# A change to a kernel

A Trainium2 kernel in raw Bass. Each change is traced through the code before it is run; then its result is given, and at the end why.

## The inputs

From the reference program:

~~~python
kernel_name = 'mk_gnn_resnorm_d4_gnn_r64_7ea764'
~~~

The reference program's inputs, by name, type and shape:

~~~text
x: float32 [50000, 96]
src: int32 [25000]
dst: int32 [25000]
edge_attr_17: float32 [25000, 17]
L0_gnn_W1: float32 [96, 17]
L0_gnn_b1: float32 [96]
L0_gnn_W2: float32 [96, 96]
L0_gnn_b2: float32 [96]
L0_gnn_Ws: float32 [96, 96]
L0_gnn_bs: float32 [96]
L0_gnn_Wn: float32 [96, 96]
L0_gnn_bn: float32 [96]
L3_gnn_W1: float32 [96, 96]
L3_gnn_b1: float32 [96]
L3_gnn_W2: float32 [96, 96]
L3_gnn_b2: float32 [96]
L3_gnn_prelu_a: float32 [96]
~~~

## The kernel

This version passes the check below. Parts that the changes do not touch are left out, as marked.

~~~python
from contextlib import ExitStack
import concourse.bass as bass
import numpy as np
from concourse import mybir
fp32 = mybir.dt.float32
bf16 = mybir.dt.bfloat16
i32 = mybir.dt.int32
ALU = mybir.AluOpType
ACT = mybir.ActivationFunctionType
AXX = mybir.AxisListType.X
N, E, D, ED = 50000, 25000, 96, 17
P = 128
EP = P - 1
U = 8
H = U // 2
NI = -(-(-(-E // EP)) // U)
NT = NI * U
# ... lines 18 to 20 left out
REST = E - FULL * EP
PAD = 65000.0
BIG = 1 << 20
TROWS = P * NT
LO = 256
HP = 98
NODES = HP * 2 * LO
MAGIC = 12582912.0
MF = 8
F_IN, F_OUT, F_DEND, F_SSTART, F_L2, F_L1 = range(6)
R_KEY, R_COL, R_W, R_L1, R_TGT = range(5)
NP_ = 125
NJ = N // NP_
J = 8
NG = NJ // J
ZROWS = LO
# ... lines 37 to 40 left out
def hold(eng, sem, value, turns):
    eng.wait_ge(sem, value)
    eng.sem_inc(turns, 1)
class Signal:
    def __init__(self, sem, first):
        self.sem, self.at = sem, first
class Chain:
    def __init__(self, eng, sem):
        self.eng, self.sem, self.n = eng, sem, 0
# ... lines 50 to 53 left out
class Program:
    def __init__(self, nc, ctx, ins, out):
        self.nc, self.ctx, self.i, self.out = nc, ctx, ins, out
        self.turns = self.sem("turns_pool")
        self.turns_act = self.sem("turns_act")
        self.turns_dve = self.sem("turns_dve")
        self.turns_sp = self.sem("turns_sp")
# ... lines 61 to 63 left out
    def sem(self, name):
        return self.ctx.enter_context(self.nc.semaphore(name))
    def shared(self, name, dma=False, pool_dma=False):
        if name not in self.counters:
            self.counters[name] = Signal(self.sem(name), 0 if pool_dma else 16 if dma else 1)
            if not pool_dma:
                self.fresh.append(self.counters[name])
        return self.counters[name]
    def start(self, eng):
        for s in self.fresh:
            eng.sem_inc(s.sem, s.at)
        self.fresh = []
    def dram(self, name, shape, dt=fp32):
        return self.nc.dram_tensor(name, shape, dt).ap()
    def build(self):
        nc, ctx = self.nc, self.ctx
        def sb(name, shape, dt=fp32):
            return ctx.enter_context(nc.sbuf_tensor(name, shape, dt))
        self.bank = [ctx.enter_context(nc.psum_tensor(f"bank{b}", [P, 512], fp32)) for b in range(8)]
        self.ident = sb("ident", [P, P])
        self.src_i = sb("src_i", [P, NT], i32)
        self.dst_i = sb("dst_i", [P, NT], i32)
# ... lines 86 to 95 left out
        self.l1 = [sb(f"l1_{k}", [P, NT], i32) for k in range(2)]
# ... lines 97 to 99 left out
        self.brow_d = self.dram("brow_d", [NT, P])
        self.brow_s = self.dram("brow_s", [NT, P])
        self.srow = self.dram("srow", [NT, P])
        self.hrow = self.dram("hrow", [NT, P])
        self.meta = self.dram("meta", [NODES, MF])
        self.rec = self.dram("rec", [TROWS, MF])
        self.agg_d = self.dram("agg_d", [N, D])
        self.agg_s = self.dram("agg_s", [N, D])
        self.x1 = self.dram("x1", [N, D])
        self.tab1 = self.dram("tab1", [2 * TROWS + ZROWS, D])
        self.tab2 = self.dram("tab2", [2 * TROWS + N, D])
        self.xp = self.dram("xp", [P, NT * D])
        self.x3 = self.dram("x3", [N, D])
        self.z1 = self.dram("z1", [N, D])
# ... lines 114 to 151 stand in the diff
            self.passes("l3a", "plain", self.z1)
            self.dense("d3")
            self.passes("l3b", "plain", self.z2)
        self.dense("d4")
    def load_edges(self):
        nc, i = self.nc, self.i
        with ExitStack() as s:
            def tmp(name, shape, dt=fp32):
                return s.enter_context(nc.sbuf_tensor(name, shape, dt))
# ... lines 161 to 171 left out
            def _(pool):
                nc.gpsimd.memset(self.ident[:, :], 0.0).then_inc(identity, 1)
                pool.wait_ge(identity, 1)
                nc.gpsimd.affine_select(out=self.ident[:, :], in_=self.ident[:, :], compare_op=ALU.not_equal, fill=1.0,
                                        base=0, pattern=[[-1, P]], channel_multiplier=1).then_inc(identity, 1)
# ... lines 177 to 222 left out
            def _(pe):
                pe.wait_ge(identity, 2)
                pe.wait_ge(made, 1)
                for k in range(2):
                    for c in range(2):
                        nc.tensor.transpose(self.bank[2 * k + c][:, 0:CH], rowf[k][:, c, :],
                                            self.ident[0:CH, 0:CH]).then_inc(turned, 1)
# ... lines 230 to 232 left out
            def tmp(name, shape, dt=fp32):
                return s.enter_context(nc.sbuf_tensor(name, shape, dt))
# ... lines 235 to 261 left out
            def steps(eng, body):
                body(0, 0)
                with eng.Fori(0, (NI - 3) // 2) as k:
                    body(k * 2 + 1, 1)
                    body(k * 2 + 2, 0)
                body(NI - 2, 1)
                body(NI - 1, 0)
# ... lines 269 to 282 left out
                def body(n, b):
                    for u in range(U):
                        hold(pool, rounded.sem, rounded.at + n * U + (u + 1), self.turns)
                        if not (isinstance(n, int) and n * U + u < 2):
                            hold(pool, looked.sem, looked.at + n * U + (u - 1), self.turns)
                        nc.gpsimd.tensor_sub(fine[u % 2][:, :], snap[u % 2][:, :], coarse[u % 2][:, :]
                                             ).then_inc(split.sem, 1)
# ... lines 290 to 298 left out
                def body(n, b):
                    if not (isinstance(n, int) and n == 0):
                        sp.wait_ge(nears.sem, nears.at + n * U)
                        sp.sem_inc(self.turns_sp, 1)
                    if not (isinstance(n, int) and n == NI - 1):
                        load(n + 1, 1 - b)
# ... lines 305 to 424 left out
            def tmp(name, shape, dt=fp32):
                return s.enter_context(nc.sbuf_tensor(name, shape, dt))
# ... lines 427 to 450 left out
            def _(pe):
                for k in range(2):
                    pe.wait_ge(totals, k + 1)
                    nc.tensor.matmul(self.bank[2 + k][0:HP, 0:1], tri[:, :], cum[:, M - 1:M], start=True,
                                     stop=True).then_inc(offs, 1)
# ... lines 456 to 489 left out
            def _(sp):
                sp.wait_ge(made, 1)
                sp.dma_start(self.meta.rearrange("(p m) f -> p (m f)", p=HP),
                             record[:, :, :].rearrange("p m f -> p (m f)")).then_inc(stored, 16)
                sp.dma_start(self.dinv_n.rearrange("(p m) f -> p (m f)", p=HP), dinv[:, :]).then_inc(stored, 16)
                sp.wait_ge(stored, 32)
    def gather_rows(self, name, table, index, width, to, copy=None, clear=()):
# ... lines 497 to 537 left out
            def _(dve):
                if clear:
                    nc.vector.memset(zero[:, :], 0.0).then_inc(blank, 1)
                dve.sem_inc(moved.sem, 2)
                with dve.Fori(0, NI) as n:
                    for h in range(2):
                        for u in range(h * H, (h + 1) * H):
                            hold(dve, filled[u].sem, filled[u].at + n * 16 + 16, self.turns_dve)
                        nc.vector.tensor_copy(to[:, bass.ds((n * U + h * H) * width, H * width)],
                                              self.G[:, h * H * width:(h + 1) * H * width]).then_inc(moved.sem, 1)
            if copy is not None:
                @block.sync
                def _(sp):
                    sp.wait_ge(moved.sem, moved.at + 2 * NI + 2)
                    sp.dma_start(copy, to[:, :]).then_inc(stored.sem, 16)
                    sp.wait_ge(stored.sem, stored.at + 16)
        for u in range(U):
            filled[u].at += 16 * NI
        picked.at += 2 * NI
# ... lines 557 to 562 stand in the diff
            def tmp(name, shape, dt=fp32):
                return s.enter_context(nc.sbuf_tensor(name, shape, dt))
            valid, rank, a, b, c, edge = (tmp(n, [P, NT]) for n in ("valid", "rank", "wa", "wb", "wc", "edge"))
            record, blank = tmp("edge_record", [P, NT, MF]), tmp("blank_record", [P, NT, MF])
            row = tmp("record_row", [P, NT], i32)
            ring = tmp("record_ring", [P, U * MF])
            ms = self.ms[:, :].rearrange("p (t f) -> p t f", f=MF)
            md = self.md[:, :].rearrange("p (t f) -> p t f", f=MF)
# ... lines 571 to 576 left out
            def _(act):
                act.wait_ge(roots, 1)
                for x in (a, b, c):
                    nc.scalar.activation(x[:, :], x[:, :], ACT.Sqrt).then_inc(rooted, 1)
            @block.sync
            def _(sp):
# ... lines 583 to 588 stand in the diff
                link = Chain(dve, chain)
                link(v.memset(blank[:, :, :], 0.0))
# ... lines 591 to 642 left out
                with dve.Fori(1, NI) as n:
                    for h in range(2):
                        hold(dve, sent[h].sem, sent[h].at + n * 16 * H, self.turns_dve)
# ... lines 646 to 652 stand in the diff
                with pool.Fori(0, NI) as n:
                    for h in range(2):
# ... lines 655 to 658 left out
                        for u in range(h * H, (h + 1) * H):
                            nc.gpsimd.indirect_dma_start(
                                out=self.rec, out_offset=bass.IndirectOffsetOnAxis(ap=self.cur[:, u:u + 1], axis=0),
                                in_=ring[:, u * MF:(u + 1) * MF], in_offset=None, bounds_check=TROWS - 1,
# ... lines 663 to 669 stand in the diff
                return s.enter_context(nc.sbuf_tensor(name, shape, dt))
            got = tmp("records", [P, NT, MF])
            step = tmp("record_step", [P, NT])
            rowb = tmp("rowb_s", [CH, 2, P])
            landed, keyed, turned, made, stored, chain = (self.sem(f"order_{n}") for n in
# ... lines 675 to 680 stand in the diff
                sp.wait_ge(made, 1)
                sp.dma_start(self.brow_s.rearrange("(c p) q -> p c q", c=2), rowb[:, :, :]).then_inc(stored, 16)
                sp.wait_ge(stored, 16)
            @block.vector
            def _(dve):
# ... lines 686 to 703 left out
                dve.sem_inc(made, 1)
            @block.tensor
            def _(pe):
                pe.wait_ge(keyed, 1)
# ... lines 708 to 820 stand in the diff
        tables = {"power": self.tab1, "smooth": self.tab2}.get(mode)
        table_at = N if mode == "smooth" else 0
        first = {"mul": self.i["x"], "plain": table, "power": self.x1,
# ... lines 824 to 829 left out
        update, smooth = mode == "power", mode == "smooth"
# ... lines 831 to 834 left out
        landed = [self.shared(f"pass_landed{h}", True) for h in range(2)]
# ... lines 836 to 839 left out
        O, G = self.O, self.G
        U, H, NI = UP, UP // 2, NT // UP
        main, carry = self.bank[0:H], self.bank[H:H + 2]
        HD = H * D
# ... lines 844 to 852 left out
        def at_cols(start, size):
            return slice(start, start + size) if isinstance(start, int) else bass.ds(start, size)
        with ExitStack() as s:
            def tmp(n, shape, dt=fp32):
                return s.enter_context(nc.sbuf_tensor(f"{name}_{n}", shape, dt))
# ... lines 858 to 1095 left out
        gated.at += tiles * (mode == "mul")
        linked.at += 1 + 2 * smooth
        selfed.at += tiles * smooth
        for h in range(2):
            updated[h].at += K * NI * update
# ... lines 1101 to 1107 stand in the diff
        R4 = 4
        x2 = self.tab2[0:N, :]
        first = {"d0": i["x"], "d1": self.x1, "d2": x2, "d3": self.z1, "d4": self.z2}[kind]
        agg = self.agg_s if kind == "d1" else self.agg_d
        norm_to = {"d0": self.x1, "d1": x2, "d2": self.x3, "d4": self.out}.get(kind)
# ... lines 1113 to 1126 stand in the diff
        rows = lambda t: t.rearrange("(p j) d -> p (j d)", p=NP_)
        LMAX = 8
        def run(eng, parts):
            def turn(it, j):
# ... lines 1131 to 1142 left out
        with ExitStack() as s:
            def tmp(n, shape, dt=fp32):
                return s.enter_context(nc.sbuf_tensor(f"{kind}_{n}", shape, dt))
            X, A, Rr = tmp("X", [NP_, B * W]), tmp("A", [NP_, B * W]), tmp("R", [NP_, B * W])
            if normed:
                C, Q = tmp("C", [NP_, B * W]), tmp("Q", [NP_, B * W])
# ... lines 1149 to 1164 left out
            def v2(x, b):
                return x[:, b * W:(b + 1) * W]
            def v3(x, b):
                return v2(x, b).rearrange("p (j d) -> p j d", d=D)
# ... lines 1169 to 1172 left out
            def data(sg, g, b, m=1):
                return sg.at + (g - b) * (16 // B) * m + 16 * m
            def before(sg, g, b, m=1):
                return sg.at + (g - b) * (16 // B) * m
            if True:
                def load(g, b):
                    eng = nc.sync
                    hold(eng, read.sem, read.at + g + 1, self.turns_sp)
# ... lines 1181 to 1188 stand in the diff
                    cols = bass.ds(g * W, W) if not isinstance(g, int) else slice(g * W, (g + 1) * W)
                    eng.dma_start(rows(norm_to)[:, cols], v2(C, b)).then_inc(stored[b].sem, 16)
                def store_z(g, b):
                    eng = nc.sync
                    hold(eng, kept.sem, kept.at + g * 2 + 2 + 4, self.turns_sp)
                    cols = bass.ds(g * W, W) if not isinstance(g, int) else slice(g * W, (g + 1) * W)
# ... lines 1195 to 1197 left out
            def _(sp):
                n = 0
                with nc.allow_non_contiguous_dma(reason="weights are transposed once"):
# ... lines 1201 to 1213 left out
                    if conv:
                        weight(dinv[:, :], self.dinv_n[0:N, :].rearrange("(p j) a -> p (j a)", p=NP_))
                        weight(bias[:, :], i["c1" if kind == "d3" else "c2"].partition_broadcast(NP_))
# ... lines 1217 to 1224 stand in the diff
                for b in range(B):
                    groups = len(range(b, NG, B))
                    if normed:
                        sp.wait_ge(stored[b].sem, stored[b].at + 16 * groups)
                    if product_to is not None:
                        sp.wait_ge(zstored[b].sem, zstored[b].at + 16 * groups)
            mm_from = {"d0": 2, "d2": 7, "d3": 4}.get(kind)
            @block.tensor
            def _(pe):
# ... lines 1234 to 1238 left out
                def turn(g, b):
                    if kind == "d0":
                        pe.wait_ge(landed[b].sem, data(landed[b], g, b, 2))
                        sources = (X, A)
                    elif kind == "d2":
                        pe.wait_ge(divided.sem, divided.at + g + 1 + B)
                        sources = (C,)
                    else:
                        pe.wait_ge(active.sem, active.at + g + 1)
# ... lines 1248 to 1255 stand in the diff
                                                           src[:, c0:c0 + D], self.ident[0:NP_, 0:NP_])
                            last.then_inc(turned.sem, 1)
# ... lines 1258 to 1270 stand in the diff
                            if kind == "d0":
                                nc.tensor.matmul(o, xt[:, r:r + NP_], wa[:, :], start=True, stop=False)
                                last = nc.tensor.matmul(o, at_[:, r:r + NP_], wb[:, :], start=False, stop=True)
# ... lines 1274 to 1289 stand in the diff
                                                 ).then_inc(copied.sem, 1)
                            k += 1
                def square(g, b):
# ... lines 1293 to 1295 left out
                def root(g, b):
# ... lines 1297 to 1303 left out
                def keep(g, b):
                    b2 = b % 2
                    act.wait_ge(product.sem, product.at + g + 1 + 2)
                    act.wait_ge(zstored[b].sem, before(zstored[b], g, b))
                    for half in range(2):
# ... lines 1309 to 1319 stand in the diff
                    parts.append((mm_from, copy))
# ... lines 1321 to 1326 stand in the diff
                if kind == "d0":
                    nc.vector.memset(xt[D:D + 2, :], 1.0).then_inc(const.sem, 1)
                else:
                    dve.sem_inc(const.sem, 1)
                dve.sem_inc(read.sem, B)
                dve.sem_inc(spread.sem, B)
# ... lines 1333 to 1339 stand in the diff
                        done[0] += 1
                        ins.then_inc(inner.sem, 1)
                        dve.wait_ge(inner.sem, inner.at + g * steps + done[0])
# ... lines 1343 to 1355 left out
                    elif kind == "d1":
                        dve.wait_ge(scaled.sem, scaled.at + g + 1)
                        link(v.scalar_tensor_tensor(out=v2(Rr, b), in0=v2(X, b), scalar=1.0 + 0.1 / THETA,
                                                    in1=v2(A, b), op0=ALU.mult, op1=ALU.add))
                    elif kind == "d2":
# ... lines 1361 to 1383 stand in the diff
                def variance(g, b):
                    dve.wait_ge(squared.sem, squared.at + g + 1)
                    dve.wait_ge(rooted.sem, rooted.at + g + 1)
                    nc.vector.tensor_reduce(out=var[:, b * J:(b + 1) * J], in_=v3(Q, b), axis=AXX, op=ALU.add
                                            ).then_inc(spread.sem, 1)
                def invert(g, b):
# ... lines 1390 to 1408 stand in the diff
                        hold(pool, copied.sem, copied.at + g * 2 + 2, self.turns)
                    pool.wait_ge(summed.sem, summed.at + g + 1)
                    nc.gpsimd.tensor_tensor(out=v3(C, b), in0=v3(Rr, b), in1=per_row(mean, b), op=ALU.add
                                            ).then_inc(centred.sem, 1)
                def divide(g, b):
# ... lines 1414 to 1420 stand in the diff
        n_src = 2 if kind == "d0" else 1
# ... lines 1422 to 1428 stand in the diff
        copied.at += 2 * B + (2 * n_src * NG if mm_from is not None else 0)
        kept.at += 4 + 2 * NG * (product_to is not None)
        for sg in (summed, squared):
            sg.at += NG * normed
        for sg in (centred, divided):
            sg.at += (NG + B) * normed
        if mm_from is not None:
# ... lines 1436 to 1446 stand in the diff
    ins = dict(x=x, src=src, dst=dst, ea=edge_attr_17, W1=W1, b1=b1, W2=W2, b2=b2, Ws=Ws, bs=bs, Wn=Wn, bn=bn,
               V1=V1, c1=c1, V2=V2, c2=c2, prelu_a=prelu_a)
# ... lines 1449 to 1453 left out
def kernel(**inputs):
# ... lines 1455 to 1460 left out
    for name in _INS:
        a = _np.ascontiguousarray(inputs[name])
        arrays[f"in_{name}_dram"] = a
        args.append(nc.dram_tensor(f"in_{name}_dram", a.shape, _mybir.dt.from_np(a.dtype), kind="ExternalInput").ap())
    for i, (shape, dtype) in enumerate(_OUTS):
        dt = _mybir.dt.from_np(_np.dtype(dtype))
        args.append(nc.dram_tensor(f"out_{i}_dram", shape, dt, kind="ExternalOutput").ap())
# ... lines 1468 to 1470 left out
~~~

## The check

Each version is built for the chip and then run in the instruction-level simulator with its race detector on. The run must end, and the outputs must be finite and agree with the reference within bounds. A version can fail by a data race, a semaphore race, a deadlock, NaN or inf, wrong values, a read of memory that it has not written, or a refusal by the build. The simulator fills memory that was never written with NaN and refuses most reads of bytes that still belong to an earlier tile. The race detector takes semaphore waits and drains, with what follows from them, as order. Queue order serves between TensorE's matmuls and transposes, except in the row-tile case below; on another engine it does not order a compute instruction's write after an earlier compute instruction's read, whatever the distance. It also counts as data races, when nothing orders them, two engines on one PSUM bank and 32-partition quadrant, reads included; two matmuls from different row tiles of one tiling mode into one bank and quadrant; and two Pool instructions in which different Q7 cores both read or both write the same 16 partitions, the cores being counted from each operand's start partition. A wait on an engine's compute instruction covers its earlier compute instructions. Most reads of SBUF or PSUM bytes last written under another tensor's name are refused, padding included.

## Change 1, to the kernel above

~~~diff
--- before.py
+++ after.py
@@ -114,38 +114,33 @@
         self.z2 = self.dram("z2", [N, D])
         self.dinv_n = self.dram("dinv_n", [NODES, 1])
         with ExitStack() as s:
-            def tmp(name, shape, dt=fp32):
-                return s.enter_context(nc.sbuf_tensor(name, shape, dt))
-            self.src_f = tmp("src_f", [P, NT])
-            self.load_edges()
-            self.cnt = tmp("cnt", [P, NT])
-            self.ms = tmp("ms", [P, NT * MF])
-            self.md = tmp("md", [P, NT * MF])
-            self.count_edges()
-            self.gather_rows("ms", self.meta, self.src_i, MF, self.ms, clear=(
-                (self.agg_d, NP_), (self.agg_s, NP_), (self.tab1[2 * TROWS:2 * TROWS + ZROWS, :], P)))
-            self.gather_rows("md", self.meta, self.dst_i, MF, self.md, clear=(
-                (self.tab1[TROWS:2 * TROWS, :], P), (self.tab2[N:N + 2 * TROWS, :], P)))
-            self.edge_records()
-        self.load_records()
+            self.T = s.enter_context(nc.sbuf_tensor("T0", [P, NT * D], fp32))
+            with ExitStack() as s2:
+                def tmp(name, shape, dt=fp32):
+                    return s2.enter_context(nc.sbuf_tensor(name, shape, dt))
+                self.src_f = tmp("src_f", [P, NT])
+                self.load_edges()
+                self.cnt = tmp("cnt", [P, NT])
+                self.ms = tmp("ms", [P, NT * MF])
+                self.md = tmp("md", [P, NT * MF])
+                self.count_edges()
+                self.gather_rows("ms", self.meta, self.src_i, MF, self.ms, clear=(
+                    (self.agg_d, NP_), (self.agg_s, NP_), (self.tab1[2 * TROWS:2 * TROWS + ZROWS, :], P)))
+                self.gather_rows("md", self.meta, self.dst_i, MF, self.md, clear=(
+                    (self.tab1[TROWS:2 * TROWS, :], P), (self.tab2[N:N + 2 * TROWS, :], P)))
+                self.edge_records()
+            self.rows = s.enter_context(nc.sbuf_tensor("rows_l0", [P, NT * P], fp32))
+            self.load_records(self.brow_d)
+            self.passes("l0", "mul")
         with ExitStack() as s:
-            self.rows = s.enter_context(nc.sbuf_tensor("rows_l0", [P, NT * P], fp32))
-            self.T = s.enter_context(nc.sbuf_tensor("T0", [P, NT * D], fp32))
-            self.load_keys(self.brow_d)
-            self.edge_mlp()
-            self.passes("l0", "mul")
-        self.dense("d0")
-        with ExitStack() as s:
-            self.rows = s.enter_context(nc.sbuf_tensor("rows_l1", [P, NT * P], fp32))
-            self.T = s.enter_context(nc.sbuf_tensor("T1", [P, NT * D], fp32))
-            self.load_keys(self.brow_s)
-            self.passes("l1", "power")
-        self.dense("d1")
-        with ExitStack() as s:
-            self.rows = s.enter_context(nc.sbuf_tensor("rows_l2", [P, NT * P], fp32))
+            self.rows = s.enter_context(nc.sbuf_tensor("rows", [P, NT * P], fp32))
+            self.dense("d0", self.brow_s)
+            with ExitStack() as s2:
+                self.T = s2.enter_context(nc.sbuf_tensor("T1", [P, NT * D], fp32))
+                self.passes("l1", "power")
+            self.dense("d1", self.brow_d)
             with ExitStack() as s2:
                 self.T = s2.enter_context(nc.sbuf_tensor("T2", [P, NT * D], fp32))
-                self.load_keys(self.brow_d)
                 self.gather_rows("t2", self.tab2, self.dst_i, D, self.T, self.xp)
                 self.passes("l2", "smooth")
             self.dense("d2")
@@ -557,6 +552,100 @@
         moved.at += 2 * NI + 2
         stored.at += 16 * (copy is not None)
         cleared.at += 16 * clears
+    def edge_mlp(self, s, block):
+        nc, i = self.nc, self.i
+        def tmp(name, shape, dt=fp32):
+            return s.enter_context(nc.sbuf_tensor(name, shape, dt))
+        def at_cols(start, size):
+            return slice(start, start + size) if isinstance(start, int) else bass.ds(start, size)
+        C = ED + 1
+        w1 = tmp("w1a", [C, D])
+        w2 = tmp("w2a", [D + 1, D])
+        ea = tmp("ea", [P, 2, U * C])
+        eat = tmp("eat", [C, U * P])
+        hid = tmp("hid", [D + 1, U * P])
+        weights, blank, in0, in1 = (self.sem(f"mlp_{n}") for n in ("weights", "blank", "in0", "in1"))
+        turned, copied, hidden, rect, product, kept = (
+            self.shared(f"mlp_{n}") for n in ("turned", "copied", "hidden", "rect", "product", "kept"))
+        landed = (in0, in1)
+        of = i["ea"]
+        def steps(eng, body):
+            with eng.Fori(0, NI // 2) as k:
+                body(k * 2, 0)
+                body(k * 2 + 1, 1)
+            body(NI - 1, 0)
+        @block.sync
+        def _(sp):
+            self.start(sp)
+            with nc.allow_non_contiguous_dma(reason="weights are transposed once"):
+                sp.dma_start(w1[0:ED, :], i["W1"].rearrange("c k -> k c")).then_inc(weights, 16)
+                sp.dma_start(w1[ED:C, :], i["b1"].rearrange("(a c) -> a c", a=1)).then_inc(weights, 16)
+                sp.dma_start(w2[0:D, :], i["W2"].rearrange("c k -> k c")).then_inc(weights, 16)
+                sp.dma_start(w2[D:D + 1, :], i["b2"].rearrange("(a c) -> a c", a=1)).then_inc(weights, 16)
+                sp.wait_ge(blank, 2)
+                def body(n, b):
+                    v = ea[:, b, :].rearrange("p (t c) -> p t c", c=C)
+                    sp.wait_ge(turned.sem, turned.at + n * 2 + 2)
+                    if isinstance(n, int):
+                        first = n * U * EP
+                        full = (E - first) // EP
+                        sp.dma_start(v[1:P, 0:full, 0:ED], of[first:first + full * EP, :].rearrange(
+                            "(t q) c -> q t c", q=EP)).then_inc(landed[b], 16)
+                        sp.dma_start(v[1:REST + 1, full:full + 1, 0:ED], of[first + full * EP:E, :].rearrange(
+                            "(t q) c -> q t c", t=1)).then_inc(landed[b], 16)
+                    else:
+                        sp.dma_start(v[1:P, :, 0:ED], of[bass.ds(n * (U * EP), U * EP), :].rearrange(
+                            "(t q) c -> q t c", q=EP)).then_inc(landed[b], 16)
+                steps(sp, body)
+        @block.vector
+        def _(dve):
+            for b in range(2):
+                nc.vector.memset(ea[:, b, :], 1.0).then_inc(blank, 1)
+            nc.vector.memset(hid[D:D + 1, :], 1.0).then_inc(blank, 1)
+        @block.tensor
+        def _(pe):
+            pe.sem_inc(turned.sem, 4)
+            pe.wait_ge(weights, 64)
+            pe.wait_ge(blank, 3)
+            def body(n, b):
+                pe.wait_ge(landed[b], 16 * (n // 2 + 2) if isinstance(n, int) else (n - b) * 8 + 16)
+                for k in range(2):
+                    pe.wait_ge(copied.sem, copied.at + n * 2)
+                    for u in range(k * H, (k + 1) * H):
+                        last = nc.tensor.transpose(self.bank[k][0:C, (u - k * H) * P:(u - k * H + 1) * P],
+                                                   ea[:, b, u * C:(u + 1) * C], self.ident[:, :])
+                    last.then_inc(turned.sem, 1)
+                for k in range(2):
+                    pe.wait_ge(copied.sem, copied.at + n * 2 + k + 1)
+                    pe.wait_ge(rect.sem, rect.at + n * 2)
+                    nc.tensor.matmul(self.bank[2 + k][0:D, :], w1[:, :], eat[:, k * H * P:(k + 1) * H * P],
+                                     start=True, stop=True).then_inc(hidden.sem, 1)
+                for k in range(2):
+                    pe.wait_ge(rect.sem, rect.at + n * 2 + k + 1)
+                    pe.wait_ge(kept.sem, kept.at + n * 2)
+                    for u in range(k * H, (k + 1) * H):
+                        last = nc.tensor.matmul(self.bank[4 + k][:, (u - k * H) * D:(u - k * H + 1) * D],
+                                                hid[:, u * P:(u + 1) * P], w2[:, :], start=True, stop=True)
+                    last.then_inc(product.sem, 1)
+            steps(pe, body)
+        @block.scalar
+        def _(act):
+            def body(n, b):
+                for k in range(2):
+                    act.wait_ge(turned.sem, turned.at + n * 2 + k + 5)
+                    act.wait_ge(hidden.sem, hidden.at + n * 2)
+                    nc.scalar.activation(eat[:, k * H * P:(k + 1) * H * P], self.bank[k][0:C, :],
+                                         ACT.Copy).then_inc(copied.sem, 1)
+                for k in range(2):
+                    act.wait_ge(hidden.sem, hidden.at + n * 2 + k + 1)
+                    act.wait_ge(product.sem, product.at + n * 2)
+                    nc.scalar.activation(hid[0:D, k * H * P:(k + 1) * H * P], self.bank[2 + k][0:D, :],
+                                         ACT.Relu).then_inc(rect.sem, 1)
+                for k in range(2):
+                    hold(act, product.sem, product.at + n * 2 + k + 1, self.turns_act)
+                    nc.scalar.activation(self.T[:, at_cols((n * U + k * H) * D, H * D)],
+                                         self.bank[4 + k][:, 0:H * D], ACT.Copy).then_inc(kept.sem, 1)
+            steps(act, body)
     def edge_records(self):
         nc = self.nc
         with ExitStack() as s:
@@ -583,6 +672,7 @@
                 sp.wait_ge(blanked, 1)
                 sp.dma_start(self.rec.rearrange("(p t) f -> p (t f)", p=P),
                              blank[:, :, :].rearrange("p t f -> p (t f)")).then_inc(stored, 16)
+            self.edge_mlp(s, block)
             @block.vector
             def _(dve):
                 v = nc.vector
@@ -646,7 +736,6 @@
                         fill_ring(n, h)
             @block.gpsimd
             def _(pool):
-                self.start(pool)
                 nc.gpsimd.iota(edge[:, :], pattern=[[EP, NT]], base=-1, channel_multiplier=1,
                                allow_small_or_imprecise_dtypes=True).then_inc(const, 1)
                 pool.wait_ge(stored, 16)
@@ -663,7 +752,7 @@
                                 oob_is_err=False).then_inc(sent[h].sem, 16)
                 for h in range(2):
                     pool.wait_ge(sent[h].sem, sent[h].at + 16 * H * NI)
-    def load_records(self):
+    def load_records(self, brow):
         nc = self.nc
         with ExitStack() as s:
             def tmp(name, shape, dt=fp32):
@@ -675,6 +764,11 @@
                                                           ("landed", "keyed", "turned", "made", "stored", "chain"))
             tiles = bass.AP(self.rec.tensor, 0, [[MF, P], [EP * MF, NT], [1, MF]])
             block = s.enter_context(nc.Block())
+            @block.scalar
+            def _(act):
+                self.shared("keys_landed", True)
+                self.start(act)
+                act.wait_ge(*self.load_keys(act, brow))
             @block.sync
             def _(sp):
                 sp.dma_start(got[:, :, :], tiles).then_inc(landed, 16)
@@ -708,113 +802,12 @@
                 for c in range(2):
                     nc.tensor.transpose(self.bank[c][0:CH, 0:P], self.key_s[:, c * CH:(c + 1) * CH],
                                         self.ident[:, :]).then_inc(turned, 1)
-    def load_keys(self, brow):
-        nc = self.nc
-        landed = self.shared("keys_landed", True)
-        with nc.Block() as block:
-            @block.sync
-            def _(sp):
-                self.start(sp)
-                sp.dma_start(self.rows[:, :], brow.rearrange("t q -> (t q)").partition_broadcast(P)
-                             ).then_inc(landed.sem, 16)
-                sp.wait_ge(landed.sem, landed.at + 16)
-        landed.at += 16
-    def edge_mlp(self):
-        nc, i = self.nc, self.i
-        with ExitStack() as s:
-            def tmp(name, shape, dt=fp32):
-                return s.enter_context(nc.sbuf_tensor(name, shape, dt))
-            C = ED + 1
-            w1 = tmp("w1a", [C, D])
-            w2 = tmp("w2a", [D + 1, D])
-            ea = tmp("ea", [P, 2, U * C])
-            eat = tmp("eat", [C, U * P])
-            hid = tmp("hid", [D + 1, U * P])
-            weights, blank, in0, in1 = (self.sem(f"mlp_{n}") for n in ("weights", "blank", "in0", "in1"))
-            turned, copied, hidden, rect, product, kept = (
-                self.shared(f"mlp_{n}") for n in ("turned", "copied", "hidden", "rect", "product", "kept"))
-            landed = (in0, in1)
-            of = i["ea"]
-            block = s.enter_context(nc.Block())
-            def steps(eng, body):
-                with eng.Fori(0, NI // 2) as k:
-                    body(k * 2, 0)
-                    body(k * 2 + 1, 1)
-                body(NI - 1, 0)
-            @block.sync
-            def _(sp):
-                self.start(sp)
-                with nc.allow_non_contiguous_dma(reason="weights are transposed once"):
-                    sp.dma_start(w1[0:ED, :], i["W1"].rearrange("c k -> k c")).then_inc(weights, 16)
-                    sp.dma_start(w1[ED:C, :], i["b1"].rearrange("(a c) -> a c", a=1)).then_inc(weights, 16)
-                    sp.dma_start(w2[0:D, :], i["W2"].rearrange("c k -> k c")).then_inc(weights, 16)
-                    sp.dma_start(w2[D:D + 1, :], i["b2"].rearrange("(a c) -> a c", a=1)).then_inc(weights, 16)
-                    sp.wait_ge(blank, 2)
-                    def body(n, b):
-                        v = ea[:, b, :].rearrange("p (t c) -> p t c", c=C)
-                        sp.wait_ge(turned.sem, turned.at + n * 2 + 2)
-                        if isinstance(n, int):
-                            first = n * U * EP
-                            full = (E - first) // EP
-                            sp.dma_start(v[1:P, 0:full, 0:ED], of[first:first + full * EP, :].rearrange(
-                                "(t q) c -> q t c", q=EP)).then_inc(landed[b], 16)
-                            sp.dma_start(v[1:REST + 1, full:full + 1, 0:ED], of[first + full * EP:E, :].rearrange(
-                                "(t q) c -> q t c", t=1)).then_inc(landed[b], 16)
-                        else:
-                            sp.dma_start(v[1:P, :, 0:ED], of[bass.ds(n * (U * EP), U * EP), :].rearrange(
-                                "(t q) c -> q t c", q=EP)).then_inc(landed[b], 16)
-                    steps(sp, body)
-            @block.vector
-            def _(dve):
-                for b in range(2):
-                    nc.vector.memset(ea[:, b, :], 1.0).then_inc(blank, 1)
-                nc.vector.memset(hid[D:D + 1, :], 1.0).then_inc(blank, 1)
-                def body(n, b):
-                    for k in range(2):
-                        dve.wait_ge(product.sem, product.at + n * 2 + k + 1)
-                        nc.vector.tensor_copy(self.T[:, bass.ds((n * U + k * H) * D, H * D)],
-                                              self.bank[4 + k][:, 0:H * D]).then_inc(kept.sem, 1)
-                steps(dve, body)
-            @block.tensor
-            def _(pe):
-                pe.sem_inc(turned.sem, 4)
-                pe.wait_ge(weights, 64)
-                pe.wait_ge(blank, 3)
-                def body(n, b):
-                    pe.wait_ge(landed[b], 16 * (n // 2 + 2) if isinstance(n, int) else (n - b) * 8 + 16)
-                    for k in range(2):
-                        pe.wait_ge(copied.sem, copied.at + n * 2)
-                        for u in range(k * H, (k + 1) * H):
-                            last = nc.tensor.transpose(self.bank[k][0:C, (u - k * H) * P:(u - k * H + 1) * P],
-                                                       ea[:, b, u * C:(u + 1) * C], self.ident[:, :])
-                        last.then_inc(turned.sem, 1)
-                    for k in range(2):
-                        pe.wait_ge(copied.sem, copied.at + n * 2 + k + 1)
-                        pe.wait_ge(rect.sem, rect.at + n * 2)
-                        nc.tensor.matmul(self.bank[2 + k][0:D, :], w1[:, :], eat[:, k * H * P:(k + 1) * H * P],
-                                         start=True, stop=True).then_inc(hidden.sem, 1)
-                    for k in range(2):
-                        pe.wait_ge(rect.sem, rect.at + n * 2 + k + 1)
-                        pe.wait_ge(kept.sem, kept.at + n * 2)
-                        for u in range(k * H, (k + 1) * H):
-                            last = nc.tensor.matmul(self.bank[4 + k][:, (u - k * H) * D:(u - k * H + 1) * D],
-                                                    hid[:, u * P:(u + 1) * P], w2[:, :], start=True, stop=True)
-                        last.then_inc(product.sem, 1)
-                steps(pe, body)
-            @block.scalar
-            def _(act):
-                def body(n, b):
-                    for k in range(2):
-                        act.wait_ge(turned.sem, turned.at + n * 2 + k + 5)
-                        act.wait_ge(hidden.sem, hidden.at + n * 2)
-                        nc.scalar.activation(eat[:, k * H * P:(k + 1) * H * P], self.bank[k][0:C, :],
-                                             ACT.Copy).then_inc(copied.sem, 1)
-                    for k in range(2):
-                        act.wait_ge(hidden.sem, hidden.at + n * 2 + k + 1)
-                        act.wait_ge(product.sem, product.at + n * 2)
-                        nc.scalar.activation(hid[0:D, k * H * P:(k + 1) * H * P], self.bank[2 + k][0:D, :],
-                                             ACT.Relu).then_inc(rect.sem, 1)
-                steps(act, body)
+    def load_keys(self, eng, brow):
+        keys = self.shared("keys_landed", True)
+        eng.dma_start(self.rows[:, :], brow.rearrange("t q -> (t q)").partition_broadcast(P)
+                      ).then_inc(keys.sem, 16)
+        keys.at += 16
+        return keys.sem, keys.at
     def passes(self, name, mode, table=None):
         nc = self.nc
         K = {"mul": 1, "plain": 1, "power": K1, "smooth": K2}[mode]
@@ -1101,7 +1094,7 @@
             stored[h].at += (K - 1) * 16 * NI
             sent[h].at += 16 * H * NI
             landed[h].at += K * NI * 16 * (mode == "smooth")
-    def dense(self, kind):
+    def dense(self, kind, brow=None):
         nc, i = self.nc, self.i
         W = J * D
         B = 4
@@ -1113,14 +1106,16 @@
         product_to = {"d2": self.z1, "d3": self.z2}.get(kind)
         normed = norm_to is not None
         conv = kind in ("d3", "d4")
-        loads = 3 if kind == "d4" else 2
+        loads = 2
         names = ("read", "turned", "copied", "product", "summed", "centred", "squared", "spread", "rooted", "inverted", "divided",
-                 "shifted", "scaled", "active", "kept", "inner")
+                 "shifted", "scaled", "active", "kept", "inner", "averaged", "added", "totalled")
         sig = {n: self.shared(f"dense_{n}") for n in names}
-        read, turned, copied, product, summed, centred, squared, spread, rooted, inverted, divided, shifted, scaled, active, kept, inner = (
+        read, turned, copied, product, summed, centred, squared, spread, rooted, inverted, divided, shifted, scaled, active, kept, inner, averaged, added, totalled = (
             sig[n] for n in names)
         landed = [self.shared(f"dense_landed{b}", True) for b in range(B)]
         stored = [self.shared(f"dense_stored{b}", True) for b in range(B)]
+        x3_there = [self.shared(f"dense_x3_{b}", True) for b in range(B)]
+        late = 2 if kind == "d4" else 0
         zstored = [self.shared(f"dense_zstored{b}", True) for b in range(B)]
         wts = self.shared("dense_weights", True)
         const = self.shared("dense_const")
@@ -1181,8 +1176,10 @@
                     cols = bass.ds(g * W, W) if not isinstance(g, int) else slice(g * W, (g + 1) * W)
                     eng.dma_start(v2(X, b), rows(first)[:, cols]).then_inc(landed[b].sem, 16)
                     eng.dma_start(v2(A, b), rows(agg)[:, cols]).then_inc(landed[b].sem, 16)
-                    if kind == "d4":
-                        eng.dma_start(v2(X3, b), rows(self.x3)[:, cols]).then_inc(landed[b].sem, 16)
+                def load_x3(g, b):
+                    hold(nc.sync, added.sem, added.at + g + 1, self.turns_sp)
+                    cols = bass.ds(g * W, W) if not isinstance(g, int) else slice(g * W, (g + 1) * W)
+                    nc.sync.dma_start(v2(X3, b), rows(self.x3)[:, cols]).then_inc(x3_there[b].sem, 16)
                 def store(g, b):
                     eng = nc.sync
                     hold(eng, divided.sem, divided.at + g + 1 + B, self.turns_sp)
@@ -1217,8 +1214,10 @@
                         weight(slope[:, :], i["prelu_a"].partition_broadcast(NP_))
                 assert n == n_w
                 parts = [(0, load)]
+                if kind == "d4":
+                    parts.append((1, load_x3))
                 if normed:
-                    parts.append((6, store))
+                    parts.append((6 + late, store))
                 if product_to is not None:
                     parts.append((8 if kind == "d2" else 5, store_z))
                 run(sp, parts)
@@ -1248,8 +1247,8 @@
                         sources = (Rr,)
                     pe.wait_ge(copied.sem, copied.at + g * 2 * len(sources) + 2 * B)
                     k = 0
-                    for src in sources:
-                        for half in range(2):
+                    for half in range(2):
+                        for src in sources:
                             for j in range(R4):
                                 c0 = b * W + (half * R4 + j) * D
                                 last = nc.tensor.transpose(self.bank[k][0:D, j * NP_:(j + 1) * NP_],
@@ -1258,13 +1257,13 @@
                             k += 1
                 def mult(g, b):
                     n_src = 2 if kind == "d0" else 1
-                    pe.wait_ge(copied.sem, copied.at + g * 2 * n_src + 2 * n_src + 2 * B)
                     if kind == "d0":
                         pe.wait_ge(read.sem, read.at + g + B - 1)
                     else:
                         pe.wait_ge(kept.sem, kept.at + g * 2 + 2)
                     b2 = b % 2
                     for half in range(2):
+                        pe.wait_ge(copied.sem, copied.at + (g * 2 + half + 1) * n_src + 2 * B)
                         for j in range(R4):
                             r = (b2 * J + half * R4 + j) * NP_
                             o = self.bank[4 + b2 * 2 + half][0:NP_, j * D:(j + 1) * D]
@@ -1274,16 +1273,18 @@
                             else:
                                 last = nc.tensor.matmul(o, xt[:, r:r + NP_], wa[:, :], start=True, stop=True)
                     last.then_inc(product.sem, 1)
-                run(pe, [(mm_from + 1, mult), (mm_from, turn)])
+                run(pe, [(mm_from, turn), (mm_from, mult)])
             @block.scalar
             def _(act):
+                if brow is not None:
+                    keys_there = self.load_keys(act, brow)
                 def copy(g, b):
                     b2 = b % 2
                     act.wait_ge(product.sem, product.at + g + 1)
                     k = 0
                     n_src = 2 if kind == "d0" else 1
-                    for to in ((xt, at_) if kind == "d0" else (xt,)):
-                        for half in range(2):
+                    for half in range(2):
+                        for to in ((xt, at_) if kind == "d0" else (xt,)):
                             act.wait_ge(turned.sem, turned.at + g * 2 * n_src + k + 1)
                             c0 = (b2 * J + half * R4) * NP_
                             nc.scalar.activation(to[0:D, c0:c0 + R4 * NP_], self.bank[k][0:D, 0:R4 * NP_], ACT.Copy
@@ -1309,11 +1310,22 @@
                         c0 = b * W + half * R4 * D
                         nc.scalar.activation(Z[:, c0:c0 + R4 * D], self.bank[4 + b2 * 2 + half][0:NP_, 0:R4 * D],
                                              ACT.Copy).then_inc(kept.sem, 1)
+                def average(g, b):
+                    hold(act, landed[b].sem, data(landed[b], g, b, loads), self.turns_act)
+                    for j in range(J):
+                        c0 = b * W + j * D
+                        col = bass.ds(g * J + j, 1) if not isinstance(g, int) else slice(g * J + j, g * J + j + 1)
+                        last = nc.scalar.activation(X[:, c0:c0 + D], X[:, c0:c0 + D], ACT.Copy, scale=dinv[:, col])
+                    last.then_inc(averaged.sem, 1)
+                if kind == "d4":
+                    act.wait_ge(wts.sem, wts.at + 16 * n_w)
                 act.wait_ge(const.sem, const.at + 2)
                 act.sem_inc(copied.sem, 2 * B)
                 act.sem_inc(kept.sem, 4)
                 act.sem_inc(rooted.sem, B)
-                parts = [(5, root), (4, square)] if normed else []
+                parts = [(5 + late, root), (4 + late, square)] if normed else []
+                if kind == "d4":
+                    parts.append((2, average))
                 if product_to is not None:
                     parts.append((mm_from + 1, keep))
                 if mm_from is not None:
@@ -1321,6 +1333,8 @@
                 if kind == "d1":
                     parts.append((2, scale_agg))
                 run(act, parts)
+                if brow is not None:
+                    act.wait_ge(*keys_there)
             @block.vector
             def _(dve):
                 nc.vector.memset(eps[:, :], 1e-5).then_inc(const.sem, 1)
@@ -1333,7 +1347,7 @@
                 dve.sem_inc(inverted.sem, B)
                 if conv:
                     dve.wait_ge(wts.sem, wts.at + 16 * n_w)
-                steps = {"d0": 3, "d1": 2, "d2": 2, "d3": 3, "d4": 6}[kind]
+                steps = {"d0": 3, "d1": 2, "d2": 2, "d3": 2, "d4": 2}[kind]
                 def residual(g, b):
                     done = [0]
                     def link(ins):
@@ -1361,23 +1375,27 @@
                         link(v.scalar_tensor_tensor(out=v2(Rr, b), in0=v2(X, b), scalar=2.0, in1=v2(A, b),
                                                     op0=ALU.mult, op1=ALU.add))
                     else:
-                        cols = bass.ds(g * J, J) if not isinstance(g, int) else slice(g * J, (g + 1) * J)
-                        link(v.tensor_tensor(out=v3(Rr, b), in0=v3(X, b),
-                                             in1=dinv[:, cols].unsqueeze(2).to_broadcast([NP_, J, D]), op=ALU.mult))
                         dve.wait_ge(shifted.sem, shifted.at + g + 1)
-                        link(v.tensor_add(v2(Rr, b), v2(Rr, b), v2(A, b)))
+                        dve.wait_ge(averaged.sem, averaged.at + g + 1)
+                        link(v.tensor_add(v2(Rr, b), v2(X, b), v2(A, b)))
                         link(v.scalar_tensor_tensor(out=v3(A, b), in0=v3(Rr, b), scalar=0.0, in1=per_feature(slope),
                                                     op0=ALU.min, op1=ALU.mult))
                         last = v.scalar_tensor_tensor(out=v2(Rr, b), in0=v2(Rr, b), scalar=0.0, in1=v2(A, b),
                                                       op0=ALU.max, op1=ALU.add)
-                        if kind == "d3":
-                            last.then_inc(active.sem, 1)
-                            dve.wait_ge(active.sem, active.at + g + 1)
-                            dve.sem_inc(read.sem, 1)
-                            return
-                        link(last)
-                        link(v.tensor_add(v2(Rr, b), v2(Rr, b), v2(X3, b)))
+                        last.then_inc(active.sem, 1)
+                        dve.wait_ge(active.sem, active.at + g + 1)
+                        dve.sem_inc(read.sem, 1)
+                        return
                     dve.sem_inc(read.sem, 1)
+                    average_of(g, b, link)
+                def x3_added(g, b):
+                    def link(ins):
+                        ins.then_inc(totalled.sem, 1)
+                        dve.wait_ge(totalled.sem, totalled.at + g + 1)
+                    dve.wait_ge(added.sem, added.at + g + 1 + B)
+                    average_of(g, b, link)
+                def average_of(g, b, link):
+                    v = nc.vector
                     link(v.tensor_reduce(out=mean[:, b * J:(b + 1) * J], in_=v3(Rr, b), axis=AXX, op=ALU.add))
                     v.tensor_single_scalar(mean[:, b * J:(b + 1) * J], mean[:, b * J:(b + 1) * J], -1.0 / D,
                                            op=ALU.mult).then_inc(summed.sem, 1)
@@ -1390,19 +1408,35 @@
                     dve.wait_ge(rooted.sem, rooted.at + g + 1 + B)
                     dve.wait_ge(divided.sem, divided.at + g + 1)
                     nc.vector.reciprocal(inv[:, b * J:(b + 1) * J], std[:, b * J:(b + 1) * J]).then_inc(inverted.sem, 1)
-                run(dve, ([(6, invert), (5, variance)] if normed else []) + [(3, residual)])
+                parts = [(6 + late, invert), (5 + late, variance)] if normed else []
+                if kind == "d4":
+                    parts.append((5, x3_added))
+                run(dve, parts + [(3, residual)])
             @block.gpsimd
             def _(pool):
                 self.start(pool)
                 if normed:
                     pool.sem_inc(centred.sem, B)
                     pool.sem_inc(divided.sem, B)
+                if kind == "d4":
+                    pool.sem_inc(added.sem, B)
                 if conv:
                     pool.wait_ge(wts.sem, wts.at + 16 * n_w)
                 def shift(g, b):
                     pool.wait_ge(landed[b].sem, data(landed[b], g, b, loads))
                     nc.gpsimd.tensor_tensor(out=v3(A, b), in0=v3(A, b), in1=per_feature(bias), op=ALU.add
                                             ).then_inc(shifted.sem, 1)
+                def average(g, b):
+                    hold(pool, landed[b].sem, data(landed[b], g, b, loads), self.turns)
+                    cols = bass.ds(g * J, J) if not isinstance(g, int) else slice(g * J, (g + 1) * J)
+                    nc.gpsimd.tensor_tensor(out=v3(X, b), in0=v3(X, b),
+                                            in1=dinv[:, cols].unsqueeze(2).to_broadcast([NP_, J, D]), op=ALU.mult
+                                            ).then_inc(averaged.sem, 1)
+                def add_x3(g, b):
+                    pool.wait_ge(active.sem, active.at + g + 1)
+                    hold(pool, x3_there[b].sem, data(x3_there[b], g, b), self.turns)
+                    nc.gpsimd.tensor_tensor(out=v2(Rr, b), in0=v2(Rr, b), in1=v2(X3, b), op=ALU.add
+                                            ).then_inc(added.sem, 1)
                 def centre(g, b):
                     hold(pool, stored[b].sem, before(stored[b], g, b), self.turns)
                     if kind == "d2":
@@ -1414,7 +1448,11 @@
                     pool.wait_ge(inverted.sem, inverted.at + g + 1 + B)
                     nc.gpsimd.tensor_tensor(out=v3(C, b), in0=v3(C, b), in1=per_row(inv, b), op=ALU.mult
                                             ).then_inc(divided.sem, 1)
-                parts = [(6, divide), (4, centre)] if normed else []
+                parts = [(6 + late, divide), (4 + late, centre)] if normed else []
+                if kind == "d4":
+                    parts.append((4, add_x3))
+                if kind == "d3":
+                    parts.append((2, average))
                 if conv:
                     parts.append((2, shift))
                 run(pool, parts)
@@ -1422,7 +1460,8 @@
         read.at += NG + B
         const.at += 2
         wts.at += 16 * n_w
-        inner.at += NG * {"d0": 3, "d1": 2, "d2": 2, "d3": 3, "d4": 6}[kind]
+        inner.at += NG * {"d0": 3, "d1": 2, "d2": 2, "d3": 2, "d4": 2}[kind]
+        totalled.at += NG * (kind == "d4")
         spread.at += B + NG * normed
         rooted.at += B + NG * normed
         inverted.at += B + NG * normed
@@ -1436,11 +1475,14 @@
             turned.at += 2 * n_src * NG
             product.at += NG + 2
         shifted.at += NG * conv
-        active.at += NG * (kind == "d3")
+        active.at += NG * conv
+        averaged.at += NG * conv
+        added.at += (NG + B) * (kind == "d4")
         scaled.at += NG * (kind == "d1")
         for b in range(B):
             groups = 16 * len(range(b, NG, B))
             landed[b].at += groups * loads
+            x3_there[b].at += groups * (kind == "d4")
             stored[b].at += groups * normed
             zstored[b].at += groups * (product_to is not None)
 def build_program(nc, x, src, dst, edge_attr_17, W1, b1, W2, b2, Ws, bs, Wn, bn, V1, c1, V2, c2, prelu_a, out):
~~~

### Trace

1. Hunks in order.
   - build: `T0` moves to an outer scope, the edge phases go inside it, `rows` is shared by l1 and l2, and `dense` gains `brow`.
   - edge_mlp becomes part of edge_records' block, and its last evacuation moves from DVE to ACT (banks 4 and 5, `kept`).
   - edge_records: `self.start(pool)` goes.
   - load_records: ACT loads the keys.
   - load_keys becomes an ACT DMA helper.
   - dense: new signals `averaged`, `added`, `totalled`, `x3_there`; X3 loaded separately; halves and sources swapped in turn and copy; mult waits per half and runs in turn's iteration; new parts average, add_x3, x3_added; counts changed.

2. Sizes. ceil(25000/127) = 197 and ceil(197/8) = 25, so NI = 25 and NT = 200. T is 200·96·4 = 76800 B and rows is 200·128·4 = 102400 B. The largest new overlaps are:
   - load_records: 179200 + got 6400 + step 800 + rowb 1024 = 187424 B.
   - d0: 102400 + five buffers of 4·768·4 = 12288 (61440) + xt and at_ at about 8000 each, about 179840 B.

   The passing code already held rows beside d2's five buffers, Z and xt, about 184100 B. d0 is below that. load_records is about 3 KiB above it, less d2's small tiles. The resident tensors are left out, so the total cannot be formed.

3. Does moving `start` in edge_records starve anyone? SP now runs `wait blanked`, the rec blank store, then `self.start(sp)`. DVE makes `blanked` after the MLP's three memsets and its own `link(v.memset(blank...))`, none of which waits on the MLP. The Python call of edge_mlp comes after the header that creates edge_records' signals, but those lines are left out. Pool's own first printed wait is `stored`, 16, which SP's DMA supplies. How a Block joins two functions of one engine is not printed; appending in call order is assumed.

4. MLP on ACT, first trip n = 0.
   - PE adds 4 to turned, so with start it is 5. SP waits 1+2 = 3 and loads ea slot 0.
   - PE transposes into banks 0 and 1. ACT waits 1+0+5 = 6, then 7, and copies.
   - PE multiplies into banks 2 and 3. ACT does relu.
   - PE waits `kept.at + 0`, fills banks 4 and 5, and increments product.
   - ACT holds product 2, then 3, and writes T columns 0:384 and 384:768.

   At n = 1, PE waits kept 1+2 = 3 before rewriting banks 4 and 5, and both ACT copies supplied that. At n = 24, `at_cols` gives slices ending at 200·96 = 19200, the end of T. Is there a cycle from ACT holding product before copy(n+1)? PE issues product(n) before the transposes of n+1, so none. The removed DVE body carried only the product wait, which `hold(act, product.sem, ...)` replaces. ACT first waits `roots`, which comes from DVE and does not depend on the MLP in the printed lines.

5. Keys. `load_records` creates keys_landed, starts it at 16 on ACT, then loads and waits 32. In d0, ACT issues the load and waits 48 at its end; d1 waits 64. brow_s is stored in load_records behind `sp.wait_ge(stored, 16)`, before d0. load_records does not write brow_d in the printed lines, and it is an older array. l1 has finished with rows before d1's block overwrites it. The DMA fills every byte of `rows` under its own name, and the final ACT wait takes the full 16, which the Trainium skill states under "DMA: Bandwidth & Descriptors" as the point where all data has landed.

6. turn, copy, mult in d0. turn writes k = 0..3 as (half 0 X, half 0 A, half 1 X, half 1 A), and copy walks the same order from bank[k] after `turned ... + k + 1`. mult half 0 waits copied at + 2g·2 + 2 + 8, both sources' first half; half 1 waits two more. turn(g+1) still waits all four copies of g, so banks 0 to 3 are free. copy(g) waits product at + g + 1; with the final count NG + 2 implying two seeds, this means mult(g−2) is done, so the xt half is free. Output banks 4 + 2·b2 are guarded by read at + g + 3, residual(g−2).

   Does running mult in turn's iteration deadlock? For d2 and d3, mult(g) needs keep(g−2). ACT runs keep(g−1) before copy(g), and keep(g−1) needs mult(g−1), which is an iteration earlier on PE. No cycle.

7. Counts in residual. d0 is printed unchanged at 3. d1 links its addition and the reduce, 2. d2 likewise 2. d3 and d4 link the add and the min·slope, 2, then return. The .at update uses the same dictionary. `totalled` gets one per d4 group, and its wait is at + g + 1. active and averaged rise NG for conv, added NG + B with B seeded by Pool.

8. d4 data flow. ACT waits wts, then landed with loads = 2, and scales X in eight disjoint column blocks; `averaged` on the last covers the others. The scale is a [P,1] pointer, which the Trainium skill allows in "ScalarE: Activation LUTs"; it says nothing of a register-held address for it. DVE waits shifted and averaged before `tensor_add`. read is raised only after active, so load(g+4) cannot overwrite X or A early. Pool's add_x3 waits active and x3_there at + (g−b)·4 + 16; slot trips give 16, 32, 48. load_x3(g) waits added at + g + 1, meaning add_x3(g−4), so the X3 slot is free. x3_added waits add_x3(g) before reducing Rr. centre(g) waits summed, hence that reduce. mean(g) is rewritten after add_x3(g), which Pool issued after centre(g−2), so centre(g−4) is covered. The guard on Rr's rewrite in residual is in the left-out lines.

9. d4 order at iteration t.
   - SP: load(t), load_x3(t−1), store(t−8).
   - Pool: divide(t−8), centre(t−6), add_x3(t−4), shift(t−2).
   - ACT: root(t−7), square(t−6), average(t−2).
   - DVE: invert(t−8), variance(t−7), x3_added(t−5), residual(t−3).

   divide needs invert(t−8), DVE's first; invert needs root from ACT's t−1. root(t−7) needs variance of the same t, which needs square from t−1. square(t−6) needs centre at t. centre needs x3_added(t−6) from t−1 and stored(t−10). load_x3 needs add_x3(t−5), from t−1. All point backwards or one way within t. Delay 8 equals LMAX.

10. d3: Pool averages X behind landed and wts, and DVE waits both averaged and shifted. Pool operands all start at partition 0, so the core split is the same.

11. No fault appears. The riskiest new access is DVE's reduce of Rr after Pool's add, closed by `dve.wait_ge(added.sem, added.at + g + 1 + B)`. What remains is builder matters: two functions per engine in one block, the scale pointer at a register offset, and space in load_records. The forecast is a pass.

Verdict before the run: it passes the check (chance of passing: 77 in 100).

### Result

The version passed the check.

## Why change 1 passed

A near version failed with a data race:

~~~text
RaceCondition: Single-core race (core 0)
READ(rows_l0) without proper synchronization with prior op WRITE(rows_l0) that updates keys_landed to 16, but this READ only waited on keys_landed >= 0. The prior op is SDMA packets on HWDGE queue of Activation (qActDynamicHW) engines 0,1,2,3,4,5,6,7,8,9,10,11,12,13,14,15 (#57 on engine 0).
Prior Instruction I-3263 : ACT DMACopy out=[dt.float32@rows_l0_set:[[25600, 128], [12800, 2], [1, 12800]]] in=[dt.float32@brow_d_set:[[0, 128], [12800, 2], [1, 12800]]] queue=qActDynamicHW mode=Copy oob_is_err=True cce_op=AluOpType.bypass single_packet=False ant_dge_precooked=True  update:S[keys_landed]+=16
[cut]
~~~

From that version to this one:

~~~diff
--- before.py
+++ after.py
@@ -767,7 +767,7 @@
             @block.scalar
             def _(act):
-                keys_there = self.load_keys(act, brow)
+                self.shared("keys_landed", True)
                 self.start(act)
-                act.wait_ge(*keys_there)
+                act.wait_ge(*self.load_keys(act, brow))
             @block.sync
             def _(sp):
~~~

The place where this could most easily have broken is the key load in `load_records`. `shared` creates `keys_landed` with `at` 16 and lists it as fresh. `start` then adds whatever `s.at` holds when it runs: `eng.sem_inc(s.sem, s.at)`.

Here `self.shared("keys_landed", True)` and `self.start(act)` come before the load. The seed is therefore 16, the DMA adds 16, and `keys.at += 16` makes `act.wait_ge(*self.load_keys(act, brow))` wait for 32. Only the whole DMA can supply the second 16, and the block ends before `passes` reads `rows_l0`.

The near version called `load_keys` first. `keys.at` was already 32 when `start` ran, so the seed alone met the wait for 32. The message agrees: the DMA `updates keys_landed to 16`, and the READ `only waited on keys_landed >= 0`.

The rule that decides the case, that the seed must be the value before the load, comes from the code. That landing needs the full 16 comes from the Trainium skill's page "DMA: Bandwidth & Descriptors". In the earlier passing kernel `load_keys` called `self.start(sp)` before its DMA.

The trace in hindsight. The forecast was right. Step 5 decided it: keys_landed is created, started at 16, loaded, and waited for at 32, with 48 and 64 in d0 and d1. Step 11 named the reduce of `Rr` as riskiest, while the near version failed at the key load.



Step 3 rested on an assumption, that two functions of one engine in a block run in call order; steps 3, 4 and 8 touch left-out lines, and step 2 left the space total open. The pass settles, for the simulator, the space, the register-held scale address and the absence of a deadlock; nothing on a chip was run.

To carry over. When a counter is seeded from a Python field that the load helper also advances, check that the seeding call is traced before the helper, by computing the seed and the wait value separately.
